# A change to a kernel

A Trainium2 kernel in raw Bass. Each change is traced through the code before it is run; then its result is given, and at the end why.

## The reference

~~~python
import numpy as np
import jax
import jax.numpy as jnp
def _softmax(x, axis=-1):
    return jax.nn.softmax(x, axis=axis)
def _gelu(x):
    return jax.nn.gelu(x, approximate=True)
def _silu(x):
    return jax.nn.silu(x)
def _sigmoid(x):
    return jax.nn.sigmoid(x)
def _layernorm(x, axis=-1, eps=1e-5):
    m = jnp.mean(x, axis=axis, keepdims=True)
    v = jnp.var(x, axis=axis, keepdims=True)
    return (x - m) / jnp.sqrt(v + eps)
def _scatter_add(tgt, idx, src, axis=0):
    return tgt.at[idx].add(src)
def _segment_sum(src, seg, n):
    return jax.ops.segment_sum(src, seg, n)
kernel_name = 'mk_rec_standalone_d1_rec_5a872a'
def setup_inputs(seed: int = 0):
    np.random.seed(seed)
    _w = jnp.asarray
    def _rec_inputs():
        import jax
        import jax.numpy as jnp
        _rk = jax.random.key(seed)
        r_inputs = -7.10856e-05 + 0.999911 * jax.random.normal(jax.random.fold_in(_rk, 1), (16384, 4096), jnp.float32)
        return r_inputs
    r_inputs = _rec_inputs()
    def _L0_rec_setup():
        import jax, jax.numpy as jnp
        import numpy as np
        B, D, L = (16384, 4096, 6)
        key = jax.random.key(seed)
        k_x, k_w = jax.random.split(key)
        inputs = jax.random.normal(k_x, (B, D), dtype=jnp.float32)
        bound = float(np.sqrt(6.0 / (D + 1)))
        w = jax.random.uniform(k_w, (L, D, 1), dtype=jnp.float32, minval=-bound, maxval=bound)
        b = jnp.zeros((L, D), dtype=jnp.float32)
        return {'inputs': inputs, 'w': w, 'b': b}
    _L0_rec_all = _L0_rec_setup()
    _L0_rec_in = {k: v for k, v in _L0_rec_all.items() if k in ('w', 'b', )}
    del _L0_rec_all
    return {
        "r_inputs": r_inputs,
        "L0_rec_w": _L0_rec_in["w"],
        "L0_rec_b": _L0_rec_in["b"],
    }
def reference(r_inputs, L0_rec_w, L0_rec_b):
    import jax
    import jax.numpy as jnp
    def _L0_rec_ref(inputs, w, b):
        import jax, jax.numpy as jnp
        import numpy as np
        B, D, L = (16384, 4096, 6)
        x0 = inputs
        def step(x, wb):
            wi, bi = wb
            xw = jnp.matmul(x, wi)
            x_new = x0 * xw + bi + x
            return (x_new, None)
        x, _ = jax.lax.scan(step, inputs, (w, b))
        return x
    y = _L0_rec_ref(r_inputs, L0_rec_w, L0_rec_b)
    return y
_drawn_inputs = setup_inputs
def setup_inputs(seed=0):
    import zlib
    import numpy as np
    out = dict(_drawn_inputs(seed))
    spreads = {'L0_rec_b': (0.0, 0.1)}
    factors = {}
    for name, (base, spread) in spreads.items():
        noise = np.random.default_rng([zlib.crc32(name.encode()), seed]).standard_normal(out[name].shape)
        drawn = base * np.exp(spread * noise) if base else spread * noise
        out[name] = jnp.asarray(drawn.astype(out[name].dtype))
    for name, factor in factors.items():
        out[name] = (out[name] * factor).astype(out[name].dtype)
    return out
~~~

## The kernel

This version passes the check below.

~~~python
from contextlib import ExitStack
import concourse.bass as bass
from concourse import mybir
F32 = mybir.dt.float32
ALU = mybir.AluOpType
ACT = mybir.ActivationFunctionType
P = 128
Q = 32
G = P // Q
TB = 2
BR = 4
KM = 2
NCHUNK = 4
LP = 8
BANK = 512
HALF_BANKS = 4
S = 16
PIECES = 4
def cross_network(nc, x, w, b, out):
    rows, D = x.shape
    L = w.shape[0]
    n_tiles = rows // P
    n_batches = n_tiles // TB
    n_slots = BR * TB
    n_rounds = n_batches // BR
    CH = D // NCHUNK
    KB = CH // Q
    HALF = HALF_BANKS * BANK
    n_halves = D // HALF
    assert L <= LP and G * LP == Q and n_tiles % n_slots == 0 and D % HALF == 0 and CH % (Q * G) == 0
    SW = D // S
    PW = D // PIECES
    QW = D // G
    w_rows = w.rearrange("l d a -> l (d a)")
    w_strips = w.rearrange("l (s n) a -> (l s) (n a)", s=S)
    b_strips = b.rearrange("l (s n) -> (l s) n", s=S)
    with ExitStack() as ctx:
        def sb(name, shape):
            return ctx.enter_context(nc.sbuf_tensor(name, shape, F32))
        def ps(name, shape):
            return ctx.enter_context(nc.psum_tensor(name, shape, F32))
        def sem(name):
            return ctx.enter_context(nc.semaphore(name))
        tiles = sb("tiles", [P, n_slots, D])
        blocks = sb("blocks", [P, NCHUNK, TB, CH])
        weights = sb("weights", [P, D // Q, Q])
        c_last = sb("c_last", [P, D])
        ones = sb("ones", [P, P])
        strips_w = sb("strips_w", [L * S, SW])
        strips_b = sb("strips_b", [L * S, SW])
        earlier = sb("earlier", [L * S, L * S])
        of_layer = sb("of_layer", [L * S, LP])
        cw_part = sb("cw_part", [L * S, 1])
        cw_diag = sb("cw_diag", [L * S, LP])
        cw = sb("cw", [P, LP])
        group_mask = sb("group_mask", [P, G])
        identity = sb("identity", [P, P])
        b_quarters = sb("b_quarters", [P, QW])
        layer_sel = sb("layer_sel", [P, KM, LP])
        spread = sb("spread", [P, TB, KM, G, Q])
        growth = sb("growth", [P, TB, LP])
        scale = sb("scale", [P, 2, TB, LP])
        w_stage = tiles[:, n_slots - 1, :]
        dots = ps("dots", [P, TB, KM, Q])
        turned = ps("turned", [P, TB, LP])
        scratch = ps("scratch", [P, G, BANK])
        strips_c = ps("strips_c", [L * S, SW])
        cw_all = ps("cw_all", [P, LP])
        x_landed = [sem(f"x_landed{s}") for s in range(n_slots)]
        y_stored = [sem(f"y_stored{s}") for s in range(n_slots)]
        w_landed = [sem(f"w_landed{g}") for g in range(G)]
        b_landed = [sem(f"b_landed{j}") for j in range(G)]
        strips_w_landed = sem("strips_w_landed")
        strips_b_landed = sem("strips_b_landed")
        stage_zeroed = sem("stage_zeroed")
        ones_ready = sem("ones_ready")
        zeros_ready = sem("zeros_ready")
        masks_built = sem("masks_built")
        weights_ready = sem("weights_ready")
        group_mask_ready = sem("group_mask_ready")
        layer_sel_ready = sem("layer_sel_ready")
        strips_c_ready = sem("strips_c_ready")
        strips_summed = sem("strips_summed")
        cw_diag_ready = sem("cw_diag_ready")
        cw_all_ready = sem("cw_all_ready")
        cw_ready = sem("cw_ready")
        scratch_filled = sem("scratch_filled")
        scratch_copied = sem("scratch_copied")
        blocks_ready = sem("blocks_ready")
        blocks_used = sem("blocks_used")
        dots_spread = sem("dots_spread")
        turned_ready = sem("turned_ready")
        growth_ready = sem("growth_ready")
        scale_ready = sem("scale_ready")
        tiles_done = sem("tiles_done")
        block = ctx.enter_context(nc.Block())
        @block.sync
        def _(sp):
            for s in range(n_slots):
                if s == n_slots - 1:
                    sp.wait_ge(weights_ready, 1)
                sp.dma_start(tiles[:, s, :], x[s * P:(s + 1) * P, :]).then_inc(x_landed[s], 16)
            for n in range(n_slots, n_tiles):
                s = n % n_slots
                sp.wait_ge(y_stored[s], n // n_slots * 16)
                sp.dma_start(tiles[:, s, :], x[n * P:(n + 1) * P, :]).then_inc(x_landed[s], 16)
        @block.gpsimd
        def _(pool):
            nc.gpsimd.memset(w_stage[:, 0:D // 2], 0.0).then_inc(stage_zeroed, 1)
            nc.gpsimd.memset(earlier[:], 0.0).then_inc(zeros_ready, 1)
            for d in range(1, L):
                pool.wait_ge(zeros_ready, d)
                nc.gpsimd.affine_select(out=earlier[:], in_=earlier[:], compare_op=ALU.not_equal, fill=1.0,
                                        base=d * S, pattern=[[-1, L * S]],
                                        channel_multiplier=1).then_inc(zeros_ready, 1)
            nc.gpsimd.memset(identity[:], 0.0).then_inc(masks_built, 1)
            pool.wait_ge(masks_built, 1)
            nc.gpsimd.affine_select(out=identity[:], in_=identity[:], compare_op=ALU.not_equal, fill=1.0,
                                    base=0, pattern=[[-1, P]], channel_multiplier=1).then_inc(masks_built, 1)
            pool.wait_ge(ones_ready, 1)
            nc.gpsimd.affine_select(out=of_layer[:], in_=ones[0:L * S, 0:LP], compare_op=ALU.is_ge, fill=0.0,
                                    base=0, pattern=[[-S, LP]], channel_multiplier=1).then_inc(masks_built, 1)
            pool.wait_ge(masks_built, 3)
            nc.gpsimd.affine_select(out=of_layer[:], in_=of_layer[:], compare_op=ALU.is_ge, fill=0.0,
                                    base=S - 1, pattern=[[S, LP]], channel_multiplier=-1).then_inc(masks_built, 1)
        @block.scalar
        def _(act):
            for j in range(G):
                act.dma_start(b_quarters[j * Q:j * Q + L, :], b[:, j * QW:(j + 1) * QW]).then_inc(b_landed[j], 16)
            act.dma_start(strips_b[:], b_strips).then_inc(strips_b_landed, 16)
            act.dma_start(strips_w[:], w_strips).then_inc(strips_w_landed, 16)
            act.wait_ge(stage_zeroed, 2)
            for g in range(G):
                at = g * Q + g
                act.dma_start(w_stage[at:at + G * (L - 1) + 1:G, :], w_rows).then_inc(w_landed[g], 16)
            c_halves = c_last[:].rearrange("p (j h n) -> p j h n", j=G, h=n_halves)
            for h in range(n_halves):
                act.wait_ge(scratch_filled, h + 1)
                nc.scalar.copy(c_halves[:, :, h, :], scratch[:]).then_inc(scratch_copied, 1)
            act.wait_ge(cw_all_ready, 1)
            nc.scalar.copy(cw[:], cw_all[:]).then_inc(cw_ready, 1)
            def spread_dots(batch):
                act.wait_ge(blocks_used, (batch + 1) * NCHUNK)
                if batch == 0:
                    act.wait_ge(group_mask_ready, 1)
                for g in range(G):
                    nc.scalar.activation(spread[:, :, :, g, :], dots[:], ACT.Copy,
                                         scale=group_mask[:, g:g + 1]).then_inc(dots_spread, 1)
            def make_growth(batch):
                act.wait_ge(turned_ready, batch + 1)
                if batch > 0:
                    act.wait_ge(scale_ready, batch * TB)
                nc.scalar.activation(growth[:], turned[:], ACT.Identity,
                                     bias=ones[:, 0:1]).then_inc(growth_ready, 1)
            def store(n):
                act.wait_ge(tiles_done, n + 1)
                act.dma_start(out[n * P:(n + 1) * P, :], tiles[:, n % n_slots, :]).then_inc(y_stored[n % n_slots], 16)
            spread_dots(0)
            make_growth(0)
            for batch in range(1, n_batches):
                store((batch - 1) * TB)
                spread_dots(batch)
                store((batch - 1) * TB + 1)
                make_growth(batch)
            for n in range(TB * PIECES):
                s = n_slots - TB + n // PIECES
                at = slice(n % PIECES * PW, (n % PIECES + 1) * PW)
                act.wait_ge(tiles_done, n_tiles - TB + n + 1)
                act.dma_start(out[(n_tiles - n_slots + s) * P:(n_tiles - n_slots + s + 1) * P, at],
                              tiles[:, s, at]).then_inc(y_stored[s], 16)
            for s in range(n_slots):
                last_stores = 1 if s < n_slots - TB else PIECES
                act.wait_ge(y_stored[s], 16 * (n_rounds - 1 + last_stores))
        @block.vector
        def _(dve):
            nc.vector.memset(w_stage[:, D // 2:D], 0.0).then_inc(stage_zeroed, 1)
            nc.vector.memset(ones[:], 1.0).then_inc(ones_ready, 1)
            def transpose_tile(t):
                dve.wait_ge(x_landed[t], 16)
                for c in range(NCHUNK):
                    last = nc.vector.transpose(blocks[:, c, t, :], tiles[:, t, c * CH:(c + 1) * CH])
                    if t == TB - 1:
                        last.then_inc(blocks_ready, 1)
            for g in range(G):
                dve.wait_ge(w_landed[g], 16)
            dve.wait_ge(stage_zeroed, 2)
            nc.vector.transpose(weights[:].rearrange("p k q -> p (k q)"), w_stage).then_inc(weights_ready, 1)
            transpose_tile(0)
            dve.wait_ge(strips_w_landed, 16)
            dve.wait_ge(strips_c_ready, 1)
            nc.vector.tensor_tensor_reduce(out=strips_w[:], in0=strips_c[:], in1=strips_w[:],
                                           scale=1.0, scalar=0.0, op0=ALU.mult, op1=ALU.add,
                                           accum_out=cw_part[:]).then_inc(strips_summed, 1)
            dve.wait_ge(strips_summed, 1)
            dve.wait_ge(masks_built, 4)
            nc.vector.tensor_scalar(cw_diag[:], of_layer[:], cw_part[:, 0:1], None, ALU.mult).then_inc(cw_diag_ready, 1)
            nc.vector.reduce_sum(group_mask[:], identity[:].rearrange("p (i g) -> p g i", g=G),
                                 mybir.AxisListType.X).then_inc(group_mask_ready, 1)
            nc.vector.reduce_sum(layer_sel[:],
                                 identity[:].rearrange("p (a m l g) -> p m l a g", m=KM, l=LP, g=G),
                                 mybir.AxisListType.XY).then_inc(layer_sel_ready, 1)
            for t in range(1, TB):
                transpose_tile(t)
            def transpose_chunks(batch, chunks):
                at = batch * TB % n_slots
                for c in chunks:
                    dve.wait_ge(blocks_used, (batch - 1) * NCHUNK + c + 1)
                    nc.vector.transpose(blocks[:, c, :, :].rearrange("p t n -> p (t n)"),
                                        tiles[:, at:at + TB, c * CH:(c + 1) * CH]
                                        ).then_inc(blocks_ready, 1)
            def scan(batch):
                dve.wait_ge(growth_ready, batch + 1)
                for t in range(TB):
                    nc.vector.tensor_tensor_scan(scale[:, batch % 2, t, 0:L], growth[:, t, 0:L], cw[:, 0:L],
                                                 1.0, ALU.mult, ALU.add).then_inc(scale_ready, 1)
            def finish(batch, t):
                s = (batch * TB + t) % n_slots
                dve.wait_ge(scale_ready, batch * TB + t + 1)
                nc.vector.scalar_tensor_tensor(out=tiles[:, s, :], in0=tiles[:, s, :],
                                               scalar=scale[:, batch % 2, t, L - 1:L], in1=c_last[:],
                                               op0=ALU.mult, op1=ALU.add).then_inc(tiles_done, 1)
            for batch in range(1, n_batches):
                for n in range(batch * TB, (batch + 1) * TB):
                    dve.wait_ge(x_landed[n % n_slots], (n // n_slots + 1) * 16)
                transpose_chunks(batch, range(0, NCHUNK // 2))
                if batch == 1:
                    dve.wait_ge(scratch_copied, n_halves)
                    dve.wait_ge(cw_ready, 1)
                scan(batch - 1)
                finish(batch - 1, 0)
                transpose_chunks(batch, range(NCHUNK // 2, NCHUNK))
                finish(batch - 1, 1)
            scan(n_batches - 1)
            dve.wait_ge(scale_ready, n_tiles)
            for n in range(TB * PIECES):
                t = n // PIECES
                s = n_slots - TB + t
                at = slice(n % PIECES * PW, (n % PIECES + 1) * PW)
                nc.vector.scalar_tensor_tensor(out=tiles[:, s, at], in0=tiles[:, s, at],
                                               scalar=scale[:, (n_batches - 1) % 2, t, L - 1:L], in1=c_last[:, at],
                                               op0=ALU.mult, op1=ALU.add).then_inc(tiles_done, 1)
        @block.tensor
        def _(pe):
            pe.wait_ge(ones_ready, 1)
            for h in range(n_halves):
                if h >= 1:
                    pe.wait_ge(scratch_copied, h)
                for j in range(G):
                    if h == 0:
                        pe.wait_ge(b_landed[j], 16)
                    last = nc.tensor.matmul(scratch[:, j, :], ones[j * Q:j * Q + L, :],
                                            b_quarters[j * Q:j * Q + L, h * BANK:(h + 1) * BANK],
                                            start=True, stop=True, tile_position=(j * Q, 0))
                last.then_inc(scratch_filled, 1)
            pe.wait_ge(strips_b_landed, 16)
            pe.wait_ge(zeros_ready, L)
            nc.tensor.matmul(strips_c[:], earlier[:], strips_b[:], start=True, stop=True).then_inc(strips_c_ready, 1)
            pe.wait_ge(cw_diag_ready, 1)
            nc.tensor.matmul(cw_all[:], ones[0:L * S, :], cw_diag[:], start=True, stop=True).then_inc(cw_all_ready, 1)
            pe.wait_ge(weights_ready, 1)
            parts = G // KM
            def batch_dots(batch, first=False):
                if not first:
                    pe.wait_ge(dots_spread, batch * G)
                for c in range(NCHUNK):
                    pe.wait_ge(blocks_ready, batch * NCHUNK + c + 1)
                    for k in range(0, KB, KM):
                        i = k // KM % parts
                        at = i * KM * Q
                        last = nc.tensor.matmul(dots[at:at + KM * Q, :, :, :],
                                                weights[:, c * KB + k:c * KB + k + KM, :],
                                                blocks[:, c, :, k * Q:(k + KM) * Q],
                                                start=(c == 0 and k < parts * KM),
                                                stop=(c == NCHUNK - 1 and k >= KB - parts * KM),
                                                tile_position=(0, at))
                    last.then_inc(blocks_used, 1)
                pe.wait_ge(dots_spread, batch * G + G)
                if not first:
                    pe.wait_ge(growth_ready, batch)
                else:
                    pe.wait_ge(layer_sel_ready, 1)
                for t in range(TB):
                    for m in range(KM):
                        last = nc.tensor.matmul(turned[:, t, :], spread[:, t, m, :, :], layer_sel[:, m, :],
                                                start=(m == 0), stop=(m == KM - 1))
                last.then_inc(turned_ready, 1)
            batch_dots(0, first=True)
            with pe.Fori(1, n_batches) as n:
                batch_dots(n)
_INS = ["r_inputs", "L0_rec_w", "L0_rec_b"]
def kernel(**inputs):
    import numpy as _np
    import concourse.bacc as _bacc
    from concourse import mybir as _mybir
    from concourse.bass_utils import run_bass_kernel_spmd as _run
    nc = _bacc.Bacc("TRN2", target_bir_lowering=False, num_devices=1)
    arrays, args = {}, []
    for name in _INS:
        a = _np.ascontiguousarray(inputs[name])
        arrays[f"in_{name}_dram"] = a
        args.append(nc.dram_tensor(f"in_{name}_dram", a.shape, _mybir.dt.from_np(a.dtype), kind="ExternalInput").ap())
    shape = tuple(arrays["in_r_inputs_dram"].shape)
    out = nc.dram_tensor("out_0_dram", shape, _mybir.dt.float32, kind="ExternalOutput").ap()
    cross_network(nc, *args, out)
    r = _run(nc, [arrays], core_ids=[0])
    return r.results[0]["out_0_dram"]
~~~

## The check

Each version is built for the chip and then run in the instruction-level simulator with its race detector on. The run must end, and the outputs must be finite and agree with the reference within bounds. A version can fail by a data race, a semaphore race, a deadlock, NaN or inf, wrong values, a read of memory that it has not written, or a refusal by the build. The simulator fills memory that was never written with NaN and refuses most reads of bytes that still belong to an earlier tile. The race detector takes semaphore waits and drains, with what follows from them, as order. Queue order serves between TensorE's matmuls and transposes, except in the row-tile case below; on another engine it does not order a compute instruction's write after an earlier compute instruction's read, whatever the distance. It also counts as data races, when nothing orders them, two engines on one PSUM bank and 32-partition quadrant, reads included; two matmuls from different row tiles of one tiling mode into one bank and quadrant; and two Pool instructions in which different Q7 cores both read or both write the same 16 partitions, the cores being counted from each operand's start partition. A wait on an engine's compute instruction covers its earlier compute instructions. Most reads of SBUF or PSUM bytes last written under another tensor's name are refused, padding included.

## Change 1, to the kernel above

~~~diff
--- before.py
+++ after.py
@@ -31,7 +31,7 @@
     SW = D // S
     PW = D // PIECES
     QW = D // G
-    w_rows = w.rearrange("l d a -> l (d a)")
+    w_quarter_rows = w.rearrange("l (j n) a -> (l j) (n a)", j=G)
     w_strips = w.rearrange("l (s n) a -> (l s) (n a)", s=S)
     b_strips = b.rearrange("l (s n) -> (l s) n", s=S)
     with ExitStack() as ctx:
@@ -55,12 +55,13 @@
         cw = sb("cw", [P, LP])
         group_mask = sb("group_mask", [P, G])
         identity = sb("identity", [P, P])
-        b_quarters = sb("b_quarters", [P, QW])
         layer_sel = sb("layer_sel", [P, KM, LP])
         spread = sb("spread", [P, TB, KM, G, Q])
         growth = sb("growth", [P, TB, LP])
         scale = sb("scale", [P, 2, TB, LP])
-        w_stage = tiles[:, n_slots - 1, :]
+        b_quarters = tiles[:, n_slots - 1, 0:QW]
+        w_quarters = tiles[:, n_slots - 1, QW:2 * QW]
+        w_turned = tiles[:, n_slots - 1, 2 * QW:3 * QW]
         dots = ps("dots", [P, TB, KM, Q])
         turned = ps("turned", [P, TB, LP])
         scratch = ps("scratch", [P, G, BANK])
@@ -72,7 +73,9 @@
         b_landed = [sem(f"b_landed{j}") for j in range(G)]
         strips_w_landed = sem("strips_w_landed")
         strips_b_landed = sem("strips_b_landed")
-        stage_zeroed = sem("stage_zeroed")
+        quarters_zeroed = sem("quarters_zeroed")
+        weights_zeroed = sem("weights_zeroed")
+        w_turned_ready = sem("w_turned_ready")
         ones_ready = sem("ones_ready")
         zeros_ready = sem("zeros_ready")
         masks_built = sem("masks_built")
@@ -94,29 +97,44 @@
         scale_ready = sem("scale_ready")
         tiles_done = sem("tiles_done")
         block = ctx.enter_context(nc.Block())
+        def weights_of(g):
+            rows = slice(g * Q, (g + 1) * Q)
+            into = weights[rows, :, g * LP:g * LP + L].rearrange("p (j k) l -> p j l k", j=G)
+            turned_rows = w_turned[rows, :].rearrange("p (k q) -> p k q", q=Q)
+            return into, turned_rows[:, :, 0:L * G].rearrange("p k (l j) -> p j l k", j=G)
         @block.sync
         def _(sp):
             for s in range(n_slots):
                 if s == n_slots - 1:
-                    sp.wait_ge(weights_ready, 1)
+                    sp.wait_ge(weights_ready, G)
+                    sp.wait_ge(scratch_filled, n_halves)
                 sp.dma_start(tiles[:, s, :], x[s * P:(s + 1) * P, :]).then_inc(x_landed[s], 16)
+                if s == 0:
+                    sp.dma_start(strips_b[:], b_strips).then_inc(strips_b_landed, 16)
+                    sp.dma_start(strips_w[:], w_strips).then_inc(strips_w_landed, 16)
             for n in range(n_slots, n_tiles):
                 s = n % n_slots
                 sp.wait_ge(y_stored[s], n // n_slots * 16)
                 sp.dma_start(tiles[:, s, :], x[n * P:(n + 1) * P, :]).then_inc(x_landed[s], 16)
         @block.gpsimd
         def _(pool):
-            nc.gpsimd.memset(w_stage[:, 0:D // 2], 0.0).then_inc(stage_zeroed, 1)
+            nc.gpsimd.memset(w_quarters, 0.0).then_inc(quarters_zeroed, 1)
+            nc.gpsimd.memset(weights[:, 0:D // Q // 2, :], 0.0).then_inc(weights_zeroed, 1)
+            nc.gpsimd.memset(identity[:], 0.0).then_inc(masks_built, 1)
+            pool.wait_ge(masks_built, 1)
+            nc.gpsimd.affine_select(out=identity[:], in_=identity[:], compare_op=ALU.not_equal, fill=1.0,
+                                    base=0, pattern=[[-1, P]], channel_multiplier=1).then_inc(masks_built, 1)
             nc.gpsimd.memset(earlier[:], 0.0).then_inc(zeros_ready, 1)
+            pool.wait_ge(w_turned_ready, 1)
+            pool.wait_ge(weights_zeroed, 2)
+            for g in range(G // 2, G):
+                place = weights_of(g)
+                nc.gpsimd.tensor_copy(place[0], place[1]).then_inc(weights_ready, 1)
             for d in range(1, L):
                 pool.wait_ge(zeros_ready, d)
                 nc.gpsimd.affine_select(out=earlier[:], in_=earlier[:], compare_op=ALU.not_equal, fill=1.0,
                                         base=d * S, pattern=[[-1, L * S]],
                                         channel_multiplier=1).then_inc(zeros_ready, 1)
-            nc.gpsimd.memset(identity[:], 0.0).then_inc(masks_built, 1)
-            pool.wait_ge(masks_built, 1)
-            nc.gpsimd.affine_select(out=identity[:], in_=identity[:], compare_op=ALU.not_equal, fill=1.0,
-                                    base=0, pattern=[[-1, P]], channel_multiplier=1).then_inc(masks_built, 1)
             pool.wait_ge(ones_ready, 1)
             nc.gpsimd.affine_select(out=of_layer[:], in_=ones[0:L * S, 0:LP], compare_op=ALU.is_ge, fill=0.0,
                                     base=0, pattern=[[-S, LP]], channel_multiplier=1).then_inc(masks_built, 1)
@@ -127,12 +145,9 @@
         def _(act):
             for j in range(G):
                 act.dma_start(b_quarters[j * Q:j * Q + L, :], b[:, j * QW:(j + 1) * QW]).then_inc(b_landed[j], 16)
-            act.dma_start(strips_b[:], b_strips).then_inc(strips_b_landed, 16)
-            act.dma_start(strips_w[:], w_strips).then_inc(strips_w_landed, 16)
-            act.wait_ge(stage_zeroed, 2)
+            act.wait_ge(quarters_zeroed, 1)
             for g in range(G):
-                at = g * Q + g
-                act.dma_start(w_stage[at:at + G * (L - 1) + 1:G, :], w_rows).then_inc(w_landed[g], 16)
+                act.dma_start(w_quarters[g * Q:g * Q + L * G, :], w_quarter_rows).then_inc(w_landed[g], 16)
             c_halves = c_last[:].rearrange("p (j h n) -> p j h n", j=G, h=n_halves)
             for h in range(n_halves):
                 act.wait_ge(scratch_filled, h + 1)
@@ -173,18 +188,22 @@
                 act.wait_ge(y_stored[s], 16 * (n_rounds - 1 + last_stores))
         @block.vector
         def _(dve):
-            nc.vector.memset(w_stage[:, D // 2:D], 0.0).then_inc(stage_zeroed, 1)
             nc.vector.memset(ones[:], 1.0).then_inc(ones_ready, 1)
+            nc.vector.memset(weights[:, D // Q // 2:D // Q, :], 0.0).then_inc(weights_zeroed, 1)
+            for g in range(G):
+                dve.wait_ge(w_landed[g], 16)
+            nc.vector.transpose(w_turned, w_quarters).then_inc(w_turned_ready, 1)
+            dve.wait_ge(w_turned_ready, 1)
+            dve.wait_ge(weights_zeroed, 2)
+            for g in range(G // 2):
+                place = weights_of(g)
+                nc.vector.tensor_copy(place[0], place[1]).then_inc(weights_ready, 1)
             def transpose_tile(t):
                 dve.wait_ge(x_landed[t], 16)
                 for c in range(NCHUNK):
                     last = nc.vector.transpose(blocks[:, c, t, :], tiles[:, t, c * CH:(c + 1) * CH])
                     if t == TB - 1:
                         last.then_inc(blocks_ready, 1)
-            for g in range(G):
-                dve.wait_ge(w_landed[g], 16)
-            dve.wait_ge(stage_zeroed, 2)
-            nc.vector.transpose(weights[:].rearrange("p k q -> p (k q)"), w_stage).then_inc(weights_ready, 1)
             transpose_tile(0)
             dve.wait_ge(strips_w_landed, 16)
             dve.wait_ge(strips_c_ready, 1)
@@ -194,10 +213,11 @@
             dve.wait_ge(strips_summed, 1)
             dve.wait_ge(masks_built, 4)
             nc.vector.tensor_scalar(cw_diag[:], of_layer[:], cw_part[:, 0:1], None, ALU.mult).then_inc(cw_diag_ready, 1)
-            nc.vector.reduce_sum(group_mask[:], identity[:].rearrange("p (i g) -> p g i", g=G),
-                                 mybir.AxisListType.X).then_inc(group_mask_ready, 1)
+            nc.vector.reduce_sum(group_mask[:],
+                                 identity[:].rearrange("p (i g l) -> p g i l", g=G, l=LP),
+                                 mybir.AxisListType.XY).then_inc(group_mask_ready, 1)
             nc.vector.reduce_sum(layer_sel[:],
-                                 identity[:].rearrange("p (a m l g) -> p m l a g", m=KM, l=LP, g=G),
+                                 identity[:].rearrange("p (a m g l) -> p m l a g", m=KM, g=G, l=LP),
                                  mybir.AxisListType.XY).then_inc(layer_sel_ready, 1)
             for t in range(1, TB):
                 transpose_tile(t)
@@ -257,7 +277,7 @@
             nc.tensor.matmul(strips_c[:], earlier[:], strips_b[:], start=True, stop=True).then_inc(strips_c_ready, 1)
             pe.wait_ge(cw_diag_ready, 1)
             nc.tensor.matmul(cw_all[:], ones[0:L * S, :], cw_diag[:], start=True, stop=True).then_inc(cw_all_ready, 1)
-            pe.wait_ge(weights_ready, 1)
+            pe.wait_ge(weights_ready, G)
             parts = G // KM
             def batch_dots(batch, first=False):
                 if not first:
~~~

### Trace

1. The hunks, in order (L=6, D=4096, G=4, Q=32, QW=1024, LP=8, n_slots=8, n_halves=2).
- `w_quarter_rows` replaces `w_rows`: shape [24, 1024], row l*4+j.
- `b_quarters`, `w_quarters` and `w_turned` become views of `tiles[:, 7]`, columns 0:1024, 1024:2048 and 2048:3072.
- `stage_zeroed` gives way to `quarters_zeroed`, `weights_zeroed`, `w_turned_ready`.
- `weights_of(g)` is new. Sync waits `weights_ready` 4 and `scratch_filled` 2 before slot 7, and issues the strip DMAs.
- Pool: two new memsets, identity moved up, copies for g=2,3.
- Scalar: strip DMAs removed, `w` loaded into `w_quarters`.
- Vector: memset of half of `weights`, transpose into `w_turned`, copies for g=0,1, new `group_mask` and `layer_sel` patterns.
- Tensor waits `weights_ready` 4.

2. Staging in slot 7. The `b` DMAs write rows 32j..32j+5 of columns 0:1024, and the matmuls read those rows after `pe.wait_ge(b_landed[j], 16)`. Pool zeroes columns 1024:2048, disjoint from them. The `w` DMAs follow `act.wait_ge(quarters_zeroed, 1)` and fill rows 32g..32g+23; rows 24..31 of each quadrant hold zero. The transpose waits on all four `w_landed[g]`, which follow from that wait, so it reads only written bytes. All three views carry the name `tiles`, for writer and reader alike.

3. Can the load of x into slot 7 overwrite the staging early? The readers of `b_quarters` are the eight scratch matmuls, the last of which brings `scratch_filled` to 2. The readers of `w_turned` are the four copies, each adding 1 to `weights_ready`; they follow `w_turned_ready`, so the transpose's read of `w_quarters` is covered too. Both waits ask for the final count, and `sp.wait_ge(weights_ready, G)` with `sp.wait_ge(scratch_filled, n_halves)` closes it.

4. Values of `weights`. The Trainium skill's "VectorE: DVE Perf Modes" says this transpose works on 32×32 blocks. So `w_turned[32g+a, 32k+r] = w_quarters[32g+r, 32k+a] = w[l, 1024j+32k+a]` with r = 4l+j. The copy places it at `weights[32g+a, 32j+k, 8g+l]`, that is w[l, 32K+a] for K = 32j+k. For g=0, K=0 it is column l; for g=3, K=127 (j=3, k=31) it is w[l, 4064+a] in column 24+l. Both operands have shape [32, 4, 6, 32]. The old column was 4l+g; the new one is 8g+l.

5. The masks must follow the new column. Partition of `dots` = 64i+32m+8g+l. `group_mask` with `(i g l)`: index 32i+8g+l, summed over i (4) and l (8), gives 1 where (p//8)%4 = g. `layer_sel` with `(a m g l)`: index 64a+32m+8g+l, a=2, gives 1 where (p//32)%2 = m and p%8 = l. Partition 75 = 64+0+8+3 yields m=0, g=1, l=3 in both. Columns l=6,7 of each group stay zero from the memsets. Both reductions stand behind `dve.wait_ge(masks_built, 4)`. The arithmetic agrees with the reference.

6. `weights` zeroing against the copies. Pool zeroes K 0:64, Vector K 64:128, each adding 1 to `weights_zeroed`. Both engines run `wait_ge(weights_zeroed, 2)` before copying, and 2 is the final count. Vector writes partitions 0:64 and Pool 64:128, so the writes are disjoint, and TensorE reads after all four increments.

7. `masks_built` after the move. Identity memset gives 1, the wait for 1, identity select gives 2, first `of_layer` select 3, the wait for 3, second select 4. All increments come from Pool in the same sequence as before, and each wait covers the earlier Pool instructions. `zeros_ready` runs 1 (memset), then 2..6 for d=1..5, and TensorE waits for 6. The counts hold.

8. Deadlock? Pool stops at `w_turned_ready`, which needs `w_landed`, which needs `quarters_zeroed`, Pool's first instruction. Vector later waits `strips_c_ready`, which needs `zeros_ready` 6, which Pool reaches after its copies; those need only Vector's earlier memset and transpose. The strip DMAs go out after slot 0, ahead of Sync's first wait. `scratch_filled` 2 needs `scratch_copied` 1 from Scalar, issued after the `w` DMAs. No cycle forms.

9. The two Pool copies, neighbours on one engine. The loop is `for g in range(G // 2, G)` with `nc.gpsimd.tensor_copy(place[0], place[1]).then_inc(weights_ready, 1)` and no wait inside. g=2 reads `w_turned[64:96]` and writes `weights[64:96]`; g=3 reads and writes partitions 96:128. The check counts cores from each operand's start partition, so in both instructions cores 0 and 1 do the work. The rule asks for different cores on the same 16 partitions. Partitions 64:80 and 80:96 appear only in the first copy, 96:112 and 112:128 only in the second. These two do not conflict.

10. The copies against unordered Pool neighbours. The Trainium skill's "GPSIMD Engine Reference" warns that consecutive Pool instructions are no barrier between cores. Before the copies stand the identity select and `nc.gpsimd.memset(earlier[:], 0.0)`. Pool's only waits in between are `w_turned_ready` 1 and `weights_zeroed` 2; the latter covers Pool only up to the `weights` memset, its second instruction. So the identity select (partitions 0:128) and the `earlier` memset (0:96) are unordered with the copies. In the memset, partitions 64:80 belong to core 4; in the g=2 copy, starting at 64, they belong to core 0. Both write. That is two cores on the same 16 partitions.

11. Does it matter that the tensors differ? `earlier` and `weights` share no bytes. The check's wording names partitions, not bytes, just as its PSUM rule names a bank and quadrant regardless of columns. Read as stated, the memset of `earlier` (core 4 writes 64:80, core 5 writes 80:96) and the g=2 copy (cores 0 and 1 write them) are a data race. The identity select adds reads and writes of 64:128 by cores 4..7 against both copies.

12. After the copies. `pool.wait_ge(zeros_ready, 1)` for d=1 is met by the `earlier` memset, which precedes the copies, so it does not cover them. The d=1 select reads and writes partitions 0:96 with core 4 on 64:80, while the g=2 copy read and wrote 64:80 with core 0. No wait on `weights_ready` stands on Pool. This is a second unordered pair of the same kind. In the earlier version every Pool operand began at partition 0, so the core map was the same throughout; these copies are the first to shift it.

13. Legality. The copies use SBUF only, start at partitions 0, 32, 64, 96, take partitions from dim 0, and have three free dimensions with steps 1024, 1, 32 (output) and 1, 4, 32 (input) elements. The reductions have at most four free dimensions, as `layer_sel` had. SBUF use falls by 4 KiB per partition with `b_quarters` gone.

14. Weighing. Values, counts and the slot 7 reuse all close. The Pool copy at start partition 64 is unordered with Pool instructions based at partition 0 on both sides, on every schedule, and it occurs in the setup. The remaining doubt is whether the rule applies across different tensors; if it needs shared bytes, the version passes. On the stated wording the forecast is a data race at the g=2 copy.

Verdict before the run: it fails with a data race (chance of passing: 36 in 100).

### Result

The version failed with a data race.

~~~text
RaceCondition: Serialization hazard (Pool instruction with Q7 core 4 reading SBUF partitions 64-79 then Pool instruction with Q7 core 0 reading SBUF partitions 64-79): the earlier instruction is Pool instruction #9 and engine Pool is only synchronized with Pool instructions through #7 when the current instruction issues; two Q7 cores both reading, or both writing, the same 16 SBUF partitions at the same time can corrupt data and hang the Pool engine (seen on trn2 hardware). Make the Pool engine wait for the earlier instruction's completion before it issues the current one.
Earlier instruction:
I-310 :  PL TensorScalarAffineSelect out=[dt.float32@identity_set:[[128, 128], [1, 128]]] in=[R[Pool_val_1065353216_311], dt.float32@identity_set:[[128, 128], [1, 128]]] base=0 pattern=[[-1, 128]] channel_multiplier=1 compare_op=AluOpType.not_equal fill_value=nan  update:S[masks_built]++1
Current instruction:
I-316 :  PL TensorCopy wait:S[weights_zeroed]>=2 out=[dt.float32@weights_set+262160:[[4096, 32], [1024, 4], [1, 6], [32, 32]]] in=[dt.float32@tiles_set+2127872:[[32768, 32], [1, 4], [4, 6], [32, 32]]]  update:S[weights_ready]++1
~~~

## Trying a fix

Step 10 found it; step 11 names the reported read. Pool #9, the identity select, reads partitions 64-79 with core 4; copy I-316 reads them with core 0; Pool is synchronized only through #7. Completion waits must stand before the copies and, for step 12's pair, after them.

~~~diff
--- before.py
+++ after.py
@@ -128,7 +128,9 @@
             pool.wait_ge(w_turned_ready, 1)
             pool.wait_ge(weights_zeroed, 2)
+            pool.wait_ge(zeros_ready, 1)
             for g in range(G // 2, G):
                 place = weights_of(g)
                 nc.gpsimd.tensor_copy(place[0], place[1]).then_inc(weights_ready, 1)
+            pool.wait_ge(weights_ready, G)
             for d in range(1, L):
                 pool.wait_ge(zeros_ready, d)
~~~

`zeros_ready` at 1 means that the `earlier` memset is complete, and the wait covers the identity select before it. `weights_ready` at 4 covers both Pool copies before the d=1 select. Four is its final count, and the Vector copies need nothing later from Pool, so no cycle forms. The two copies touch disjoint partitions. The remaining risk is a separate fault that the first message hid, since the failing run stopped early. Chance of passing: 88 in 100.

The patched version passed the check.

The pass confirms that the two waits together close the hazard in the simulator; the patched version was not run on a chip, and neither wait was tested alone. It cures the fault. The cause's "must stand" is too strong: moving the copies off Pool would also do. `pool.wait_ge(weights_ready, G)` counts Vector's two copies as well, so Pool also waits for them, which this hazard does not ask for; a separate semaphore for Pool's copies would avoid that.

## Why change 1 failed

The rule comes from the check: cores are counted from each operand's start partition, and two cores may not both read, or both write, the same 16 partitions unordered, whatever the tensors. Before the change every Pool operand started at partition 0, so each 16 partitions kept one core throughout and no wait was needed for this. The message says that the hazard can corrupt data and hang the Pool engine, as seen on trn2.

The trace in hindsight. Steps 10 and 11 decided it, and step 12 named the pair after the copies. Step 10 led with the write pair against the `earlier` memset; the message names the read pair with the `identity` select, which step 11 listed second. The result settles step 14's doubt: the rule applies across tensors, here `identity` and `tiles`. The patched version keeps the layout and masks, and its pass supports steps 4 and 5 in the simulator.

To carry over. When a change adds or moves a Pool instruction, or removes a Pool wait, and the Pool operands do not all start at the same partition, work out which core serves each 16 partitions in that instruction and in every Pool instruction before and after it that no wait or drain orders with it. Compare reads with reads and writes with writes by partition, even where the tensors share no bytes.
